# A change to a kernel

A Trainium2 kernel in raw Bass. Each change is traced through the code before it is run; then its result is given, and at the end why.

## The inputs

From the reference program:

~~~python
kernel_name = 'mk_gnn_ffn_d1_gnn_r32_7e50d7'
~~~

The reference program's inputs, by name, type and shape:

~~~text
x: float32 [3125, 256]
src: int32 [50000]
dst: int32 [50000]
L0_gnn_conv_weight: float32 [256, 256]
L0_gnn_conv_bias: float32 [256]
L0_gnn_self_weight: float32 [256, 256]
L0_gnn_bias: float32 [256]
L0_gnn_gamma: float32 [256]
L0_gnn_beta: float32 [256]
L0_ffn_gate_w: float32 [256, 8]
L0_ffn_gate_b: float32 [8]
L0_ffn_w1: float32 [8, 256, 1024]
L0_ffn_b1: float32 [8, 1024]
L0_ffn_w2: float32 [8, 1024, 256]
L0_ffn_b2: float32 [8, 256]
~~~

## The kernel

This version passes the check below. Parts that the changes do not touch are left out, as marked.

~~~python
from contextlib import ExitStack
from math import ceil
import concourse.bass as bass
from concourse import mybir
ALU = mybir.AluOpType
ACT = mybir.ActivationFunctionType
AX_X = mybir.AxisListType.X
F32 = mybir.dt.float32
F32R = mybir.dt.float32r
BF16 = mybir.dt.bfloat16
I32 = mybir.dt.int32
NT = 25
MARGIN = 4
BATCH = 8
DPG = 2
TB = 3
XG = 5
EPS = 1e-5
ROUND = 12582912.0
NOWHERE = 1.0e6
FLT_MAX = 3.4028234663852886e38
CAPACITY_FACTOR = 1.25
INFINITE = 1.0e4
LG = 4
T_BANKS = (5, 6, 7)
TURN = 3
E_BANKS = (4, 1)
L_BANKS = (2, 3)
def gnn_then_moe(nc, x, src, dst, conv_w, conv_b, self_w, self_b, gamma, beta,
                 gate_w, gate_b, w1, b1, w2, b2, out):
    N, D = x.shape
    E = src.shape[0]
    NX, _, F = w1.shape
    NP = N // NT
    NCH = E // NP
    CPT = NCH // NT
    WIN = CPT + 2 * MARGIN
    RING = 2 * CPT
    NB = WIN // BATCH
    KD = D // 128
    KF = F // 128
    CAP = max(1, ceil(CAPACITY_FACTOR * N / NX))
    SLOTS = 512
    SP4 = ceil(CAP / 4)
    SC = 4 * SP4
    TOK, PRB, RES = D, D + 1, D + 4
    ROW = RES + D
    GRP = 100
    NG = NCH // GRP
    HALVES = ((0, KD * F), (KD * F, KD * F + KF * D))
    BN_POOL = (1, 2, 3)
    ROUTES = ((0, 3 * LG), (3 * LG, NT))
    NQ = ceil(NT / LG)
    TX = NT // XG
    DC = NCH // (XG * DPG)
    NDEG = XG * DPG
    def owner(t):
        if t // TX == XG - 1:
            return "dve"
        return "pool" if t // TX >= 1 and t % TX >= 2 else "act"
    def h2_count(who, tiles):
        return sum(owner(t) == who for t in range(tiles))
    assert NT * NP == N and NCH * NP == E and CPT * NT == NCH and SC <= SLOTS
    assert WIN % BATCH == 0 and MARGIN * 2 == BATCH and NT % 2 == 1 and NX % 2 == 0
    table = nc.dram_tensor("message_table", (N, D), F32).ap()
    slots = nc.dram_tensor("dispatched_rows", (NX * SLOTS, ROW), F32).ap()
    with ExitStack() as ctx:
        def sb(name, shape, dt=F32):
            return ctx.enter_context(nc.sbuf_tensor(name, shape, dt))
        def sem(name):
            return ctx.enter_context(nc.semaphore(name))
        FB = 4
        part_a, part_b, part_c, part_d = 52 * 1024, NT * D * FB, RING * D * FB, 12 * 1024
        part_e = 2 * (KD * F + KF * D) * FB
        part_f = (KD * F + KF * D) * FB
        arena_at = ceil(nc.sbuf_base / 32) * 32
        sb("arena", [128, (part_a + part_b + part_c + part_d + part_e + part_f) // FB])
        class Part:
            def __init__(self, start, size):
                self.at, self.end = arena_at + start, arena_at + start + size
            def place(self, name, shape, dt=F32):
                size = 2 if dt == BF16 else 4
                for n in shape[1:]:
                    size *= n
                t = nc.alloc_sbuf_tensor_at(name, shape, dt, offset=self.at)
                self.at += ceil(size / 32) * 32
                assert self.at <= self.end, name
                return t
        starts = [0, part_a, part_a + part_b, part_a + part_b + part_c, part_a + part_b + part_c + part_d,
                  part_a + part_b + part_c + part_d + part_e]
        def part(n):
            return Part(starts[n], (part_a, part_b, part_c, part_d, part_e, part_f)[n])
        XY = part(0).place("XY", [NP, NT, ROW])
        Y = XY[:, :, 0:D]
        X = XY[:, :, RES:ROW]
        Z = part(1).place("Z", [NP, NT, D])
        G = part(2).place("G", [NP, RING, D])
        OH = part(3).place("OH", [NP, WIN, NP])
# ... lines 99 to 109 left out
        p = part(2)
        lgT = p.place("lgT", [NX, 2, LG * NP])
        t8a = p.place("t8a", [NP, NT, NX])
        t8b = p.place("t8b", [NP, NT, NX])
        raw = part(5).place("raw", [128, KD * F + KF * D])
        w_hi, w_lo = [], []
# ... lines 116 to 122 left out
        R = p.place("R", [SP4, 2, 4, D])
# ... lines 124 to 132 left out
        def w1_of(a):
            return a[:, 0:KD * F].rearrange("p (k f) -> p k f", k=KD)
        def w2_of(a):
            return a[:, KD * F:].rearrange("p (k d) -> p k d", k=KF)
        empty = sb("empty", [SP4, 1, ROW])
        ident = sb("ident", [128, 128])
# ... lines 139 to 163 left out
        std = sb("std", [NP, NT])
        rstd = sb("rstd", [NP, NT])
        nmr = sb("nmr", [NP, NT])
        rstd1 = sb("rstd1", [NP, NT])
        sqdeg = sb("sqdeg", [NT, NP])
# ... lines 169 to 175 left out
        bnr = sb("bnr", [NP, 4, D])
        lg = sb("lg", [NP, NT, NX])
        pick = sb("pick", [NP, NT, NX], BF16)
        v25 = sb("v25", [NP, 5, NT])
        slot_i = sb("slot_i", [NP, NT], I32)
        tok_i = sb("tok_i", [SP4, 2, 4], I32)
        PS = ctx.enter_context(nc.psum_tensor("PS", [128, 8, 512], F32))
# ... lines 183 to 215 left out
        out_init = sem("out_init")
        var2_ready, std2_ready, nmr_ready, h2_turned, h2T_ready = (
            sem(s) for s in ("var2_ready", "std2_ready", "nmr_ready", "h2_turned", "h2T_ready"))
        h2_ready = {who: sem(f"h2_ready_{who}") for who in ("act", "pool", "dve")}
        logits_done, logits_copied, logits_turned = (
            sem(s) for s in ("logits_done", "logits_copied", "logits_turned"))
        shifted, exped, picked, counted, slots_ready, probs_ready, scattered = (
            sem(s) for s in ("shifted", "exped", "picked", "counted", "slots_ready", "probs_ready", "scattered"))
        raw_ld = [sem(f"raw_ld{half}") for half in range(2)]
        w_hi_ready, w_lo_ready = sem("w_hi_ready"), sem("w_lo_ready")
# ... lines 226 to 232 left out
        NCONST = 10
        block = ctx.enter_context(nc.Block())
        def one(n):
            return bass.ds(n, 1)
        def hold(eng, s, n):
            eng.wait_ge(s, n)
            eng.sem_inc(passed, 1)
        def past(n):
            return n + 1
        def free(g, k):
            return TX * g + max(0, k - 1)
        @block.sync
        def _(sp):
            def edge_list(a):
                return a.rearrange("(k p j) -> p k j", k=NG, j=NP)
            sp.dma_start(erow[:, 0], edge_list(dst)).then_inc(dst_ld, 16)
            xt = x.rearrange("(t p) d -> p t d", p=NP)
# ... lines 250 to 253 left out
            def weights(e, first=False):
                sources = (w1[one(e)].rearrange("a (k p) f -> p (a k) f", p=128),
                           w2[one(e)].rearrange("a (k p) d -> p (a k) d", p=128))
                for half, (place, source) in enumerate(zip((w1_of(raw), w2_of(raw)), sources)):
                    if not first:
                        sp.wait_ge(w_hi_ready, 2 * e - 1 + half)
                        sp.wait_ge(w_lo_ready, 2 * e - 1 + half)
                    sp.dma_start(place, source).then_inc(raw_ld[half], 16)
            def load_rows(e, b):
                sp.dma_start(R[:, b], slots[bass.ds(e * SLOTS, SC), 0:D]
                             .rearrange("(p j) c -> p j c", j=4)).then_inc(r_ld[b], 16)
            def load_tail(e, b):
                sp.dma_start(tail[:, b], slots[bass.ds(e * SLOTS, SC), D:ROW]
                             .rearrange("(p j) c -> p j c", j=4)).then_inc(tail_ld[b], 16)
            weights(0, True)
            sp.wait_ge(consts, NCONST)
            for e in range(NX):
                sp.dma_start(slots[e * SLOTS:e * SLOTS + SC, :].rearrange("(p j) c -> p j c", j=4),
                             empty[:].to_broadcast([SP4, 4, ROW])).then_inc(empties_stored, 16)
            tt = table.rearrange("(t p) d -> p t d", p=NP)
            for g in range(XG):
# ... lines 275 to 287 left out
            sp.wait_ge(out_init, 16 * XG)
            sp.dma_start(b2row[:], b2.rearrange("(a e) d -> a e d", a=1).to_broadcast([SP4, NX, D])).then_inc(b2_ld, 16)
            def inputs(e, b):
                sp.wait_ge(r_turned, e - 1)
                load_rows(e, b)
                weights(e)
            def tokens(e, i, b):
                sp.wait_ge(y_ready, e - 1)
                load_tail(e, b)
                sp.wait_ge(placed[b], 64 * i)
                sp.sem_inc(yb_free, 1)
# ... lines 299 to 310 left out
        def _(pool):
# ... lines 312 to 344 left out
            pool.tensor_tensor(Y[:, a:z, :], Y[:, a:z, :],
                               dinv[:, a:z].unsqueeze(2).to_broadcast([NP, TX, D]), ALU.mult).then_inc(y_scaled[4], 1)
            pool.wait_ge(table_stored, 16 * XG)
            def gather_half(half, i):
# ... lines 349 to 385 left out
            for n, g in enumerate(BN_POOL):
                piece = Z[:, g * TX:(g + 1) * TX, :]
                pool.tensor_tensor(piece, piece, bnr[:, 2].unsqueeze(1).to_broadcast([NP, TX, D]),
                                   ALU.mult).then_inc(pool_step, 1)
                pool.wait_ge(pool_step, 4 + n)
                pool.tensor_tensor(piece, piece, bnr[:, 3].unsqueeze(1).to_broadcast([NP, TX, D]),
                                   ALU.add).then_inc(bn_part, 1)
            for t in range(NT):
                if owner(t) == "pool":
                    pool.wait_ge(nmr_ready, 2 + t // TX + 1)
                    pool.tensor_scalar(Y[:, t, :], X[:, t, :], rstd[:, t:t + 1], nmr[:, t:t + 1],
                                       ALU.mult, ALU.add).then_inc(h2_ready["pool"], 1)
            for n, (t0, t1) in enumerate(ROUTES):
                pool.wait_ge(slots_ready, n + 1)
                pool.wait_ge(probs_ready, n + 1)
                for who in h2_ready:
                    if h2_count(who, t1) > 0:
                        pool.wait_ge(h2_ready[who], h2_count(who, t1))
                for t in range(t0, t1):
                    if t == 0:
                        pool.wait_ge(empties_stored, 16 * NX)
                    pool.indirect_dma_start(
                        out=slots, out_offset=bass.IndirectOffsetOnAxis(ap=slot_i[:, t:t + 1], axis=0),
                        in_=XY[:, t, :], in_offset=None,
                        bounds_check=NX * SLOTS - 1, oob_is_err=False).then_inc(scattered, 16)
            pool.wait_ge(scattered, 16 * NT)
            pool.wait_ge(out_init, 16 * XG)
            def low_parts(e, b):
                for half, (a, z) in enumerate(HALVES):
                    hold(pool, w_hi_ready, 2 * e + half + 1)
                    pool.tensor_tensor(w_lo[b][:, a:z], raw[:, a:z], w_hi[b][:, a:z].bitcast(F32),
                                       ALU.subtract).then_inc(w_lo_ready, 1)
            def place_rows(e, b):
                hold(pool, y_ready, e + 1)
                for j in range(4):
                    pool.indirect_dma_start(
                        out=out, out_offset=bass.IndirectOffsetOnAxis(ap=tok_i[:, b, j:j + 1], axis=0),
                        in_=yb[:, b, j, :], in_offset=None,
                        bounds_check=N - 1, oob_is_err=False).then_inc(placed[b], 16)
# ... lines 425 to 432 left out
        def _(act):
# ... lines 434 to 436 left out
            for c, v in enumerate((conv_b, self_b, gamma, beta)):
                act.dma_start(rows[:, c], v.rearrange("(a d) -> a d", a=1).to_broadcast([NP, D])).then_inc(rows_ld, 16)
            act.dma_start(wg[:], gate_w.rearrange("(k p) e -> p k e", p=128)).then_inc(gate_ld, 16)
            act.dma_start(gb[:], gate_b.rearrange("(e a) -> e a", a=1)).then_inc(gate_ld, 16)
# ... lines 441 to 448 left out
            def copy_hT(g, k):
                act.wait_ge(h_turned, past(TX * g + k + 1))
                act.wait_ge(xw_done, past(free(g, k)))
                act.activation(hT[:, k % 2], PS[:, 3 + k % 2, 0:KD * NP].rearrange("p (k n) -> p k n", k=KD),
                               ACT.Copy).then_inc(hT_ready, 1)
            def copy_xw(g, k):
                act.wait_ge(xw_done, past(TX * g + k + 1))
                act.activation(Y[:, one(TX * g + k), :].rearrange("p a d -> p (a d)"), PS[0:NP, 5 + k % 2, 0:D],
                               ACT.Copy).then_inc(xw_copied, 1)
# ... lines 458 to 463 left out
            def layernorm(g, first, k):
                act.wait_ge(h_turned, past(TX * (g - 1) + k + 1))
                t = one(first + k)
                act.activation(h5[:, k], X[:, t, :].rearrange("p a d -> p (a d)"), ACT.Identity, bias=nmr[:, t],
                               scale=rstd[:, t]).then_inc(h_ready, 1)
            act.wait_ge(nmr_ready, 1)
            for k in range(TX):
                layernorm(XG, 0, k)
# ... lines 472 to 481 left out
            def stage(i, half, first=False):
                if not first:
                    for s in range(half * CPT, (half + 1) * CPT):
                        act.wait_ge(gathered[s], 16 * i)
                act.activation(idx[:, half * CPT:(half + 1) * CPT],
                               srcT[:, bass.ds(RING * i + half * CPT, CPT)], ACT.Copy).then_inc(idx_staged, 1)
            stage(0, 0, True)
            stage(0, 1, True)
            def copy_self(g, first, k):
                act.wait_ge(xw_done, past(TX * g + k + 1))
                act.activation(Z[:, one(first + k), :].rearrange("p a d -> p (a d)"), PS[0:NP, 5 + k % 2, 0:D],
                               ACT.Copy).then_inc(xw_copied, 1)
            def second_lap(g, first, last=False):
                for k in range(TX):
                    copy_hT(g, k)
                    if k >= 1:
                        copy_self(g, first, k - 1)
                    if not last:
                        layernorm(g + 1, first + TX, k)
                copy_self(g, first, TX - 1)
            with act.Fori(XG, 2 * XG - 1) as g:
                second_lap(g, TX * (g - XG))
            second_lap(2 * XG - 1, NT - TX, last=True)
            def high_parts(e, b):
                for half, (a, z) in enumerate(HALVES):
                    act.wait_ge(raw_ld[half], 16 * (e + 1))
                    act.activation(w_hi[b][:, a:z], raw[:, a:z], ACT.Copy).then_inc(w_hi_ready, 1)
            def square(t, b, done):
                act.wait_ge(dev_ready, t + 1)
                act.activation(dev[:, b, 1], dev[:, b, 0], ACT.Square).then_inc(done, 1)
            def two_squares(i):
                stage(i, 0)
                square(2 * i - 2, 0, squared)
                stage(i, 1)
                square(2 * i - 1, 1, squared)
            two_squares(1)
            act.wait_ge(missed, 1)
            high_parts(0, 0)
            with act.Fori(2, NT // 2) as i:
                two_squares(i)
            stage(NT // 2, 0)
            square(NT - 3, 0, squared)
            square(NT - 2, 1, squared)
            square(NT - 1, 0, squared)
            act.wait_ge(flag_ready, 1)
            late = act.value_load(flag[0:1, 0:1], min_val=0, max_val=E)
            with act.If(late > 0):
                with act.Fori(0, NT) as t:
                    act.wait_ge(fx_dev, t + 1)
                    act.activation(dev[:, 0, 1], dev[:, 0, 0], ACT.Square).then_inc(fx_squared, 1)
            act.wait_ge(bn_scale, 1)
            act.activation(bnr[:, 1], bnr[:, 0], ACT.Sqrt, bias=eps[0:NP, 0:1]).then_inc(bnstd, 1)
            act.wait_ge(gate_ld, 32)
            def copy_h2T(t):
                act.wait_ge(h2_turned, t + 1)
                if t >= TB:
                    act.wait_ge(logits_done, t - TB + 1)
                act.activation(hT[:, t % TB], PS[:, T_BANKS[t % TB], 0:KD * NP].rearrange("p (k n) -> p k n", k=KD),
                               ACT.Copy).then_inc(h2T_ready, 1)
            def copy_logits(q):
                n = min(LG, NT - LG * q)
                act.wait_ge(logits_done, LG * q + n)
                if q >= 2:
                    act.wait_ge(logits_turned, q - 1)
                act.activation(lgT[:, q % 2, 0:n * NP], PS[0:NX, E_BANKS[q % 2], 0:n * NP], ACT.Identity,
                               bias=gb[:]).then_inc(logits_copied, 1)
            def copy_tile(t):
                copy_h2T(t)
                if t % LG == AFTER - 1 and t >= LG:
                    copy_logits(t // LG - 1)
            AFTER = 2
            for g in range(XG):
                act.wait_ge(var2_ready, g + 1)
                act.activation(std[:, g * TX:(g + 1) * TX], mv[:, g * TX:(g + 1) * TX, 1], ACT.Sqrt,
                               bias=eps[0:NP, 0:1]).then_inc(std2_ready, 1)
                if g >= 1:
                    for t in range((g - 1) * TX, g * TX):
                        copy_tile(t)
                if g < XG - 1:
                    act.wait_ge(nmr_ready, 2 + g + 1)
                for t in range(g * TX, (g + 1) * TX):
                    if owner(t) == "act":
                        act.activation(Y[:, t, :], X[:, t, :], ACT.Identity, bias=nmr[:, t:t + 1],
                                       scale=rstd[:, t:t + 1]).then_inc(h2_ready["act"], 1)
            def exp_part(n):
                t0, t1 = ROUTES[n]
                act.wait_ge(shifted, n + 1)
                act.activation(t8b[:, t0:t1], t8a[:, t0:t1], ACT.Exp).then_inc(exped, 1)
            for t in range((XG - 1) * TX, NT):
                copy_tile(t)
                if t == NT - 1 - TURN:
                    exp_part(0)
            for q in range(NQ - 2, NQ):
                copy_logits(q)
            exp_part(1)
            act.wait_ge(b1_ready, 1)
            def high_rows(e):
                act.wait_ge(r_turned, e + 1)
                act.activation(buf_hi[:], PS[:, 0:KD, 0:SC], ACT.Copy).then_inc(buf_hi_ready, 1)
            def hidden(e):
                for f in range(KF):
                    act.wait_ge(hid_done, KF * e + f + 1)
                    act.wait_ge(hid_lo_ready, past(KF * e + f - 1) if f >= 2 else past(KF * e))
                    act.activation(hid[:, f % 2], PS[:, 2 + f % 2, 0:SC], ACT.Relu,
                                   bias=b1c[:, one(KF * e + f)]).then_inc(hid_relu, 1)
                    act.wait_ge(hid_relu, KF * e + f + 1)
                    act.wait_ge(ffn_done, past(e))
                    act.activation(hid_hi[:, f], hid[:, f % 2], ACT.Copy).then_inc(hid_hi_ready, 1)
            high_rows(0)
            act.wait_ge(scattered, 16 * NT)
            act.wait_ge(out_init, 16 * XG)
            hidden(0)
            high_parts(1, 1)
            high_rows(1)
            with act.Fori(1, NX // 2) as i:
                for b in range(2):
                    hidden(2 * i - 1 + b)
                    high_rows(2 * i + b)
                    high_parts(2 * i + b, b)
            hidden(NX - 1)
        @block.tensor
        def _(pe):
            for s in (h_turned, xw_done, ffn_done):
                pe.sem_inc(s, 1)
            pe.sem_inc(deg_counted, DPG)
            pe.wait_ge(ident_ready, 1)
            idn = ident[0:NP, 0:NP]
            def turn_edges(which):
                pe.wait_ge(erow_conv, which + 1)
                for k in range(NG):
                    mm = pe.transpose(PS[0:NP, which, k * GRP:(k + 1) * GRP], erow_f[:, which, k],
                                      ident[0:GRP, 0:GRP])
                mm.then_inc(erow_turned, 1)
            turn_edges(0)
            def turn_h(g, k):
                pe.wait_ge(h_ready, TX * g + k + 1)
                pe.wait_ge(hT_ready, past(free(g, k)))
                for c in range(KD):
                    mm = pe.transpose(PS[:, 3 + k % 2, c * NP:(c + 1) * NP], h5[:, k, c * 128:(c + 1) * 128], idn)
                mm.then_inc(h_turned, 1)
            def times_w(g, k, which):
                pe.wait_ge(hT_ready, past(TX * g + k + 1))
                pe.wait_ge(xw_copied, past(free(g, k)))
                for c in range(KD):
                    mm = pe.matmul(PS[0:NP, 5 + k % 2, 0:D], hT[:, k % 2, c], wcs[:, c, which * D:(which + 1) * D],
                                   start=(c == 0), stop=(c == KD - 1))
                mm.then_inc(xw_done, 1)
            def count(g, b):
                pe.wait_ge(onehot_deg, DPG * g + b + 1)
                for k in range(DC):
                    mm = pe.matmul(PS[0:NT, 2, 0:NP], onq[:, b, :, k], onr[:, b, :, k],
                                   start=False, stop=False, skip_group_check=True)
                mm.then_inc(deg_counted, 1)
# ... lines 635 to 672 left out
            def sum_dev(t, b, ready, stop=False):
                pe.wait_ge(ready, t + 1)
                for c in range(2):
                    mm = pe.matmul(PS[0:NP, 2 + c, 0:D], ones[:], dev[:, b, c], start=False, stop=stop,
                                   skip_group_check=True)
                return mm
            def zero_sums():
                for c in range(2):
                    pe.matmul(PS[0:NP, 2 + c, 0:D], nought[:], rows[:, 0], start=True, stop=False,
                              skip_group_check=True)
# ... lines 683 to 688 left out
            def two_tiles(i):
                aggregate(2 * i, 0, -MARGIN, 0, WIN, i)
                sum_dev(2 * i - 2, 0, squared).then_inc(dev_summed, 1)
                aggregate(2 * i + 1, 1, half, 0, WIN, i)
                sum_dev(2 * i - 1, 1, squared).then_inc(dev_summed, 1)
            two_tiles(1)
            pe.wait_ge(missed, 1)
            pe.matmul(PS[0:1, 7, 0:1], ones[:, 0:1], missing[:], start=True, stop=True).then_inc(missed_sum, 1)
            with pe.Fori(2, NT // 2) as i:
                two_tiles(i)
            aggregate(NT - 1, 0, -MARGIN, 0, CPT + MARGIN, NT // 2)
            sum_dev(NT - 3, 0, squared).then_inc(dev_summed, 1)
            sum_dev(NT - 2, 1, squared).then_inc(dev_summed, 1)
            sum_dev(NT - 1, 0, squared, stop=True).then_inc(dev_summed, 1)
            pe.wait_ge(flag_ready, 1)
            late = pe.value_load(flag[0:1, 0:1], min_val=0, max_val=E)
            with pe.If(late > 0):
                with pe.Fori(0, NCH) as c:
                    with pe.Fori(0, NT) as t:
                        pe.wait_ge(fx_gathered, 16 * (c + 1))
                        pe.wait_ge(fx_onehot, NT * c + t + 1)
                        pe.matmul(PS[0:NP, 4, 0:D], OH[:, 0], G[:, 0, :], start=True, stop=True).then_inc(fx_mm, 1)
                zero_sums()
                with pe.Fori(0, NT) as t:
                    sum_dev(t, 0, fx_squared).then_inc(fx_summed, 1)
            pe.wait_ge(gate_ld, 32)
            def turn_h2(t):
                pe.wait_ge(h2_ready[owner(t)], h2_count(owner(t), t + 1))
                if t >= TB:
                    pe.wait_ge(h2T_ready, t - TB + 1)
                for k in range(KD):
                    mm = pe.transpose(PS[:, T_BANKS[t % TB], k * NP:(k + 1) * NP], Y[:, t, k * 128:(k + 1) * 128], idn)
                mm.then_inc(h2_turned, 1)
            def logits(t):
                q, n = t // LG, t % LG
                pe.wait_ge(h2T_ready, t + 1)
                if n == 0 and q >= 2:
                    pe.wait_ge(logits_copied, q - 1)
                for k in range(KD):
                    mm = pe.matmul(PS[0:NX, E_BANKS[q % 2], n * NP:(n + 1) * NP], wg[:, k], hT[:, t % TB, k],
                                   start=(k == 0), stop=(k == KD - 1))
                mm.then_inc(logits_done, 1)
            def turn_logits(q):
                pe.wait_ge(logits_copied, q + 1)
                for t in range(LG * q, min(NT, LG * (q + 1))):
                    mm = pe.transpose(PS[0:NP, L_BANKS[t >= ROUTES[1][0]], t * NX:(t + 1) * NX],
                                      lgT[:, q % 2, (t % LG) * NP:(t % LG + 1) * NP], ident[0:NX, 0:NX])
                mm.then_inc(logits_turned, 1)
            def count_tokens(n):
                t0, t1 = ROUTES[n]
                pe.wait_ge(picked, n + 1)
                counts = PS[0:NP, 0, 0:NT * NX].rearrange("p (t e) -> p t e", e=NX)
                pe.matmul(counts[:, t0:t1], upper[:], pick[:, t0:t1], start=True, stop=False, skip_group_check=True)
                for t in range(t1 - 1):
                    a = max(t + 1, t0)
                    mm = pe.matmul(counts[:, a:t1], ones_bf[:], pick[:, t].unsqueeze(1).to_broadcast([NP, t1 - a, NX]),
                                   start=False, stop=(t == t1 - 2), skip_group_check=True)
                mm.then_inc(counted, 1)
            for t in range(NT):
                turn_h2(t)
                if t >= TB - 1:
                    done = t - TB + 1
                    logits(done)
                    if done % LG == 2 and done >= LG:
                        turn_logits(done // LG - 1)
                if t == NT - 1 - TURN:
                    count_tokens(0)
            for t in range(NT - TB + 1, NT):
                logits(t)
            for q in range(NQ - 2, NQ):
                turn_logits(q)
            count_tokens(1)
            def turn_rows(e, i, b):
                pe.wait_ge(r_ld[b], 16 * (i + 1))
                for j in range(4):
                    for k in range(KD):
                        mm = pe.transpose(PS[:, k, j * SP4:(j + 1) * SP4], R[:, b, j, k * 128:(k + 1) * 128],
                                          ident[0:SP4, 0:SP4])
                mm.then_inc(r_turned, 1)
            def hidden(e, b):
                pe.wait_ge(buf_hi_ready, e + 1)
                pe.wait_ge(buf_lo_ready, e + 1)
                pe.wait_ge(w_hi_ready, 2 * e + 1)
                pe.wait_ge(w_lo_ready, 2 * e + 1)
                h, l = w1_of(w_hi[b]), w1_of(w_lo[b])
                for f in range(KF):
                    cols = slice(f * 128, (f + 1) * 128)
                    if f >= 2:
                        pe.wait_ge(hid_relu, KF * e + f - 1)
                    for k in range(KD):
                        pe.matmul(PS[:, 2 + f % 2, 0:SC], h[:, k, cols], buf_hi[:, k], start=(k == 0), stop=False)
                        pe.matmul(PS[:, 2 + f % 2, 0:SC], h[:, k, cols], buf_lo[:, k], start=False, stop=False)
                        mm = pe.matmul(PS[:, 2 + f % 2, 0:SC], l[:, k, cols], buf_hi[:, k],
                                       start=False, stop=(k == KD - 1))
                    mm.then_inc(hid_done, 1)
            def results(e, b):
                pe.wait_ge(w_hi_ready, 2 * e + 2)
                pe.wait_ge(w_lo_ready, 2 * e + 2)
                pe.wait_ge(y_copied, past(4 * e))
                h, l = w2_of(w_hi[b]), w2_of(w_lo[b])
                for f in range(KF):
                    pe.wait_ge(hid_lo_ready, past(KF * e + f + 1))
                    for j in range(4):
                        cols = slice(j * SP4, (j + 1) * SP4)
                        o = PS[0:SP4, 4 + j, 0:D]
                        pe.matmul(o, hid_hi[:, f, cols], h[:, f], start=(f == 0), stop=False)
                        pe.matmul(o, hid_hi[:, f, cols], l[:, f], start=False, stop=False)
                        mm = pe.matmul(o, hid_lo[:, f, cols], h[:, f], start=False, stop=(f == KF - 1))
                mm.then_inc(ffn_done, 1)
            turn_rows(0, 0, 0)
            hidden(0, 0)
            turn_rows(1, 0, 1)
            results(0, 0)
            with pe.Fori(1, NX // 2) as i:
                hidden(2 * i - 1, 1)
                turn_rows(2 * i, i, 0)
                results(2 * i - 1, 1)
                hidden(2 * i, 0)
                turn_rows(2 * i + 1, i, 1)
                results(2 * i, 0)
            hidden(NX - 1, 1)
            results(NX - 1, 1)
        @block.vector
        def _(dve):
            done = [0]
            def link(ins):
                done[0] += 1
                ins.then_inc(dve_step, 1)
                dve.wait_ge(dve_step, done[0])
            def flat(a):
                return a.rearrange("p a d -> p (a d)")
            for s in (y_copied, hid_lo_ready):
                dve.sem_inc(s, 1)
# ... lines 822 to 824 left out
            def layer_stats(g, ready):
                for t in range(g * TX, (g + 1) * TX):
                    ins = dve.bn_stats(stats[:, t], X[:, t, :])
                link(ins)
                for t in range(g * TX, (g + 1) * TX):
                    ins = dve.bn_aggr(mv[:, t], stats[:, t])
                ins.then_inc(ready, 1)
            def layer_rstd(g, root):
                dve.wait_ge(root, g + 1)
                return dve.reciprocal(rstd[:, g * TX:(g + 1) * TX], std[:, g * TX:(g + 1) * TX])
            for g in range(XG):
                dve.wait_ge(x_ld[g], 16)
                layer_stats(g, var_ready)
                if g == 0:
                    dve.wait_ge(erow_turned, 1)
                    link(dve.tensor_copy(dstT[:], PS[0:NP, 0, 0:NCH]))
                    link(dve.tensor_scalar(qf[:], dstT[:], 1.0 / NP, 0.5 / NP - 0.5, ALU.mult, ALU.add))
                    link(dve.tensor_scalar(rf[:], qf[:], ROUND, None, ALU.add))
                    link(dve.tensor_scalar(qf[:], rf[:], ROUND, None, ALU.subtract))
                    dve.tensor_copy(q_bf[:], qf[:])
                    link(dve.scalar_tensor_tensor(out=r_bf[:], in0=qf[:], scalar=-float(NP), in1=dstT[:],
                                                  op0=ALU.mult, op1=ALU.add))
                if g == 1:
                    dve.wait_ge(src_ld, 16)
# ... lines 849 to 853 left out
            dve.wait_ge(rstd_ready, NT)
            dve.scalar_tensor_tensor(out=nmr[:], in0=mv[:, :, 0], scalar=-1.0, in1=rstd[:], op0=ALU.mult,
                                     op1=ALU.mult).then_inc(nmr_ready, 1)
            dve.tensor_scalar(rstd1[:], rstd[:], 1.0, None, ALU.add).then_inc(nmr_ready, 1)
            def layernorm(g, first):
                dve.wait_ge(h_turned, past(TX * g))
                for k in range(TX):
                    dve.tensor_scalar(h5[:, k], flat(X[:, one(first + k), :]), mv[:, one(first + k), 0],
                                      rstd[:, one(first + k)], ALU.subtract, ALU.mult).then_inc(h_ready, 1)
            with dve.Fori(0, XG) as g:
                layernorm(g, TX * g)
                for b in range(DPG):
                    dve.wait_ge(deg_counted, DPG * g + b + 1)
                    c = bass.ds(DC * (DPG * g + b), DC)
                    dve.tensor_tensor(onq[:, b], q_bf[:, c].unsqueeze(1).to_broadcast([NP, NT, DC]), lanes[:, 0:NT],
                                      ALU.is_equal)
                    dve.tensor_tensor(onr[:, b], r_bf[:, c].unsqueeze(1).to_broadcast([NP, NP, DC]), lanes[:],
                                      ALU.is_equal).then_inc(onehot_deg, 1)
            dve.wait_ge(degsqrt_turned, 1)
            dve.reciprocal(dinv[:], PS[0:NP, 0, 0:NT]).then_inc(dinv_ready, 1)
            dve.wait_ge(dinv_ready, 1)
            dve.wait_ge(xw_copied, past(NT))
            for g in range(2):
                a, z = g * TX, (g + 1) * TX
                dve.tensor_tensor(Y[:, a:z, :], Y[:, a:z, :], dinv[:, a:z].unsqueeze(2).to_broadcast([NP, TX, D]),
                                  ALU.mult).then_inc(y_scaled[g], 1)
            def onehot_tile(t, par, skip, end, first=False):
                n = end - skip
                dve.tensor_scalar(dloc[:, par, skip:end], dstT[:, bass.ds(CPT * t - MARGIN + skip, n)],
                                  tile0[:, one(t)], None, ALU.subtract).then_inc(dloc_ready, 1)
                dve.wait_ge(dloc_ready, t + 1)
                for b in range(NB):
                    if not first:
                        dve.wait_ge(batch_done, NB * (t - 1) + b + 1)
                    for k in range(max(skip, b * BATCH), min(end, (b + 1) * BATCH)):
                        ins = dve.tensor_scalar(OH[:, k], lane[:], dloc[:, par, k:k + 1], None, ALU.is_equal)
                    ins.then_inc(onehots, 1)
            onehot_tile(0, 0, MARGIN, WIN, first=True)
            dve.wait_ge(nmr_ready, 2)
            dve.wait_ge(rows_ld, 64)
            link(dve.tensor_tensor(bnr[:, 0], rows[:, 0], rows[:, 1], ALU.add))
            with dve.Fori(XG, 2 * XG) as g:
                first = TX * (g - XG)
                dve.wait_ge(h_ready, TX * (g + 1))
                for k in range(TX):
                    t = one(first + k)
                    ins = dve.tensor_scalar(flat(X[:, t, :]), flat(X[:, t, :]), rstd1[:, t], nmr[:, t],
                                            ALU.mult, ALU.add)
                ins.then_inc(xh_ready, 1)
                dve.wait_ge(xw_copied, past(TX * (g + 1)))
                piece = Z[:, bass.ds(first, TX), :]
                dve.tensor_tensor(piece, piece, bnr[:, 0].unsqueeze(1).to_broadcast([NP, TX, D]), ALU.add) \
                   .then_inc(z_biased, 1)
            for g in range(XG):
                dve.wait_ge(y_scaled[g], TX if g in (2, 3) else 1)
            dve.wait_ge(z_biased, XG)
            def own_messages(t):
                dve.scalar_tensor_tensor(out=flat(Z[:, one(t), :]), in0=flat(Y[:, one(t), :]), scalar=dinv[:, one(t)],
                                         in1=flat(Z[:, one(t), :]), op0=ALU.mult, op1=ALU.add).then_inc(own_added, 1)
            def finish_tile(t, par):
                dve.wait_ge(own_added, t + 1)
                dve.wait_ge(batch_done, NB * (t + 1))
                dve.scalar_tensor_tensor(out=flat(Z[:, one(t), :]), in0=PS[0:NP, par, 0:D], scalar=dinv[:, one(t)],
                                         in1=flat(Z[:, one(t), :]), op0=ALU.mult, op1=ALU.add).then_inc(z_done, 1)
            def deviate(t, b, first=False):
                if not first:
                    dve.wait_ge(dev_summed, t - 1)
                dve.tensor_tensor(dev[:, b, 0], flat(Z[:, one(t), :]), shift[:], ALU.subtract).then_inc(dev_ready, 1)
            dve.memset(nought[:], 0.0)
            link(dve.memset(XY[:, :, D:RES], 0.0))
            link(dve.tensor_copy(XY[:, :, TOK], tokid[:]))
            own_messages(0)
            onehot_tile(1, 1, 0, WIN)
# ... lines 927 to 940 left out
            link(dve.tensor_tensor(qf[:], dstT[:], hi[:], ALU.is_ge))
            link(dve.tensor_tensor(rf[:], rf[:], qf[:], ALU.add))
            dve.reduce_sum(missing[:], rf[:], axis=AX_X).then_inc(missed, 1)
            link(dve.scalar_tensor_tensor(out=qf[:], in0=dstT[:], scalar=1.0, in1=rf[:], op0=ALU.add, op1=ALU.mult))
            link(dve.tensor_scalar(qf[:], qf[:], -1.0, None, ALU.add))
            dve.wait_ge(missed_sum, 1)
            dve.tensor_copy(flag[:], PS[0:1, 7, 0:1]).then_inc(flag_ready, 1)
# ... lines 948 to 964 left out
            deviate(NT - 2, 1)
            finish_tile(NT - 1, 0)
            dve.wait_ge(z_done, NT)
            deviate(NT - 1, 0)
            late = dve.value_load(flag[0:1, 0:1], min_val=0, max_val=E)
            with dve.If(late > 0):
                with dve.Fori(0, NCH) as c:
                    dve.tensor_scalar(fx_loc[:], tile0[:], -1.0, qf[:, one(c)], ALU.mult, ALU.add) \
                       .then_inc(fx_located, 1)
                    dve.tensor_copy(fx_idx[:], srcT[:, one(c)]).then_inc(fx_staged, 1)
                    with dve.Fori(0, NT) as t:
                        dve.wait_ge(fx_located, c + 1)
                        dve.tensor_scalar(OH[:, 0], lane[:], fx_loc[:, one(t)], None, ALU.is_equal) \
                           .then_inc(fx_onehot, 1)
                        dve.wait_ge(fx_mm, NT * c + t + 1)
                        dve.scalar_tensor_tensor(out=flat(Z[:, one(t), :]), in0=PS[0:NP, 4, 0:D],
                                                 scalar=dinv[:, one(t)], in1=flat(Z[:, one(t), :]),
                                                 op0=ALU.mult, op1=ALU.add).then_inc(fx_added, 1)
                        dve.wait_ge(fx_added, NT * c + t + 1)
                dve.wait_ge(dev_summed, NT)
                with dve.Fori(0, NT) as t:
                    dve.tensor_tensor(dev[:, 0, 0], flat(Z[:, one(t), :]), shift[:], ALU.subtract).then_inc(fx_dev, 1)
                    hold(dve, fx_summed, t + 1)
            dve.wait_ge(dev_summed, NT)
            link(dve.tensor_scalar(bnr[:, 3], PS[0:NP, 2, 0:D], 1.0 / N, None, ALU.mult))
            dve.tensor_tensor(shift[:], shift[:], bnr[:, 3], ALU.add)
            link(dve.tensor_tensor(bnr[:, 2], bnr[:, 3], bnr[:, 3], ALU.mult))
            dve.scalar_tensor_tensor(out=bnr[:, 0], in0=PS[0:NP, 3, 0:D], scalar=1.0 / N, in1=bnr[:, 2],
                                     op0=ALU.mult, op1=ALU.subtract).then_inc(bn_scale, 1)
            dve.wait_ge(bnstd, 1)
            link(dve.reciprocal(bnr[:, 2], bnr[:, 1]))
            link(dve.tensor_tensor(bnr[:, 2], bnr[:, 2], rows[:, 2], ALU.mult))
            link(dve.tensor_tensor(bnr[:, 3], shift[:], bnr[:, 2], ALU.mult))
            dve.tensor_tensor(bnr[:, 3], rows[:, 3], bnr[:, 3], ALU.subtract).then_inc(bn_rows, 1)
            dve.wait_ge(bn_rows, 1)
            def layer_norms(g):
                link(layer_rstd(g, std2_ready))
                a, z = g * TX, (g + 1) * TX
                dve.scalar_tensor_tensor(out=nmr[:, a:z], in0=mv[:, a:z, 0], scalar=-1.0, in1=rstd[:, a:z],
                                         op0=ALU.mult, op1=ALU.mult).then_inc(nmr_ready, 1)
            def scale_and_shift(g):
                piece = Z[:, g * TX:(g + 1) * TX, :]
                link(dve.tensor_tensor(piece, piece, bnr[:, 2].unsqueeze(1).to_broadcast([NP, TX, D]), ALU.mult))
                link(dve.tensor_tensor(piece, piece, bnr[:, 3].unsqueeze(1).to_broadcast([NP, TX, D]), ALU.add))
            scale_and_shift(0)
            for g in range(XG):
                a, z = g * TX, (g + 1) * TX
                if g in BN_POOL:
                    dve.wait_ge(bn_part, g - BN_POOL[0] + 1)
                dve.scalar_tensor_tensor(out=X[:, a:z, :], in0=Z[:, a:z, :], scalar=0.0, in1=X[:, a:z, :],
                                         op0=ALU.max, op1=ALU.add).then_inc(x2_ready, 1)
                dve.wait_ge(x2_ready, g + 1)
                layer_stats(g, var2_ready)
                if g >= 1:
                    layer_norms(g - 1)
                if g == 1:
                    scale_and_shift(XG - 1)
            layer_norms(XG - 1)
            dve.wait_ge(nmr_ready, 2 + XG)
            for t in range(NT):
                if owner(t) == "dve":
                    dve.tensor_scalar(Y[:, t, :], X[:, t, :], rstd[:, t:t + 1], nmr[:, t:t + 1],
                                      ALU.mult, ALU.add).then_inc(h2_ready["dve"], 1)
            counts = PS[0:NP, 0, 0:NT * NX].rearrange("p (t e) -> p t e", e=NX)
            def route(n):
                t0, t1 = ROUTES[n]
                nt = t1 - t0
                best, total, chosen, place, lost = (v25[:, c, t0:t1] for c in range(5))
                def wide(a):
                    return a.unsqueeze(2).to_broadcast([NP, nt, NX])
                logit = PS[0:NP, L_BANKS[n], 0:NT * NX].rearrange("p (t e) -> p t e", e=NX)[:, t0:t1]
                work, picks = lg[:, t0:t1], pick[:, t0:t1]
                dve.wait_ge(logits_turned, ceil(t1 / LG))
                link(dve.tensor_reduce(best, logit, AX_X, ALU.max))
                dve.tensor_tensor(t8a[:, t0:t1], logit, wide(best), ALU.subtract).then_inc(shifted, 1)
                link(dve.tensor_tensor(work, logit, wide(best), ALU.is_equal))
                link(dve.tensor_tensor(work, work, rank[:, t0:t1], ALU.mult))
                link(dve.tensor_reduce(chosen, work, AX_X, ALU.max))
                dve.tensor_tensor(picks, work, wide(chosen), ALU.is_equal).then_inc(picked, 1)
                dve.wait_ge(picked, n + 1)
                dve.wait_ge(counted, n + 1)
                link(dve.tensor_tensor(work, counts[:, t0:t1], picks, ALU.mult))
                link(dve.tensor_reduce(place, work, AX_X, ALU.add))
                dve.tensor_scalar(lost, place, float(CAP), NOWHERE, ALU.is_gt, ALU.mult)
                link(dve.scalar_tensor_tensor(out=place, in0=chosen, scalar=-float(SLOTS), in1=place,
                                              op0=ALU.mult, op1=ALU.add))
                dve.scalar_tensor_tensor(out=slot_i[:, t0:t1], in0=place, scalar=float(NX * SLOTS - 1), in1=lost,
                                         op0=ALU.add, op1=ALU.add).then_inc(slots_ready, 1)
            def probabilities(n):
                t0, t1 = ROUTES[n]
                dve.wait_ge(exped, n + 1)
                link(dve.tensor_reduce(v25[:, 1, t0:t1], t8b[:, t0:t1], AX_X, ALU.add))
                dve.reciprocal(XY[:, t0:t1, PRB], v25[:, 1, t0:t1]).then_inc(probs_ready, 1)
            for n in range(len(ROUTES)):
                route(n)
                probabilities(n)
            def low_rows(e):
                dve.wait_ge(buf_hi_ready, e + 1)
                dve.tensor_tensor(buf_lo[:], PS[:, 0:KD, 0:SC], buf_hi[:].bitcast(F32),
                                  ALU.subtract).then_inc(buf_lo_ready, 1)
            def low_hidden(e):
                for f in range(KF):
                    dve.wait_ge(hid_hi_ready, KF * e + f + 1)
                    dve.tensor_tensor(hid_lo[:, f], hid[:, f % 2], hid_hi[:, f].bitcast(F32),
                                      ALU.subtract).then_inc(hid_lo_ready, 1)
            base, LINKS = done[0], 7
            def take_results(e, b):
                dve.wait_ge(ffn_done, past(e + 1))
                dve.wait_ge(yb_free, e + 1)
                for j in range(4):
                    dve.tensor_tensor(yb[:, b, j], PS[0:SP4, 4 + j, 0:D], flat(b2row[:, one(e), :]),
                                      ALU.add).then_inc(y_copied, 1)
            def finish(e, i, b):
                n = 0
                def then(ins):
                    nonlocal n
                    n += 1
                    ins.then_inc(dve_step, 1)
                    hold(dve, dve_step, LINKS * e + (base + n))
                hold(dve, tail_ld[b], 16 * (i + 1))
                dve.tensor_copy(tok_i[:, b], tail[:, b, :, TOK - D])
                dve.wait_ge(y_copied, past(4 * e + 4))
                for j in range(4):
                    ins = dve.tensor_scalar(yb[:, b, j], yb[:, b, j], tail[:, b, j, PRB - D:PRB - D + 1], None,
                                            ALU.mult)
                then(ins)
                y = yb[:, b].rearrange("p j d -> p (j d)")
                then(dve.tensor_scalar(fin_a[:], y, FLT_MAX, None, ALU.is_le))
                then(dve.scalar_tensor_tensor(out=fin_b[:], in0=y, scalar=-FLT_MAX, in1=fin_a[:],
                                              op0=ALU.is_ge, op1=ALU.subtract))
                then(dve.tensor_scalar(fin_b[:], fin_b[:], INFINITE, None, ALU.mult))
                then(dve.scalar_tensor_tensor(out=fin_a[:].bitcast(I32), in0=y, scalar=-FLT_MAX, in1=fin_a[:],
                                              op0=ALU.is_ge, op1=ALU.mult))
                then(dve.copy_predicated(fin_b[:], fin_a[:].bitcast(I32), y))
                then(dve.tensor_tensor(yb[:, b], fin_b[:].rearrange("p (j d) -> p j d", j=4),
                                       tail[:, b, :, RES - D:ROW - D], ALU.add))
                dve.sem_inc(y_ready, 1)
                assert n == LINKS
            low_rows(0)
            low_hidden(0)
            low_rows(1)
            dve.wait_ge(b2_ld, 16)
            with dve.Fori(1, NX // 2) as i:
                take_results(2 * i - 2, 0)
                low_hidden(2 * i - 1)
                low_rows(2 * i)
                finish(2 * i - 2, i - 1, 0)
                take_results(2 * i - 1, 1)
                low_hidden(2 * i)
                low_rows(2 * i + 1)
                finish(2 * i - 1, i - 1, 1)
            take_results(NX - 2, 0)
            low_hidden(NX - 1)
# ... lines 1118 to 1120 left out
INPUTS = ["x", "src", "dst", "L0_gnn_conv_weight", "L0_gnn_conv_bias", "L0_gnn_self_weight", "L0_gnn_bias",
          "L0_gnn_gamma", "L0_gnn_beta", "L0_ffn_gate_w", "L0_ffn_gate_b", "L0_ffn_w1", "L0_ffn_b1",
          "L0_ffn_w2", "L0_ffn_b2"]
def kernel(**inputs):
# ... lines 1125 to 1129 left out
    for name in INPUTS:
        a = np.ascontiguousarray(inputs[name])
        arrays[f"in_{name}"] = a
        args.append(nc.dram_tensor(f"in_{name}", a.shape, mybir.dt.from_np(a.dtype), kind="ExternalInput").ap())
    shape = arrays["in_x"].shape
    args.append(nc.dram_tensor("out", shape, F32, kind="ExternalOutput").ap())
    gnn_then_moe(nc, *args)
    r = run_bass_kernel_spmd(nc, [arrays], core_ids=[0])
    return r.results[0]["out"]
~~~

## The check

Each version is built for the chip and then run in the instruction-level simulator with its race detector on. The run must end, and the outputs must be finite and agree with the reference within bounds. A version can fail by a data race, a semaphore race, a deadlock, NaN or inf, wrong values, a read of memory that it has not written, or a refusal by the build. The simulator fills memory that was never written with NaN and refuses most reads of bytes that still belong to an earlier tile.

## Change 1, to the kernel above

~~~diff
--- before.py
+++ after.py
@@ -23,7 +23,7 @@
 INFINITE = 1.0e4
 LG = 4
 T_BANKS = (5, 6, 7)
-TURN = 3
+TURN = 2
 E_BANKS = (4, 1)
 L_BANKS = (2, 3)
 def gnn_then_moe(nc, x, src, dst, conv_w, conv_b, self_w, self_b, gamma, beta,
@@ -549,7 +549,7 @@
                 copy_h2T(t)
                 if t % LG == AFTER - 1 and t >= LG:
                     copy_logits(t // LG - 1)
-            AFTER = 2
+            AFTER = 1
             for g in range(XG):
                 act.wait_ge(var2_ready, g + 1)
                 act.activation(std[:, g * TX:(g + 1) * TX], mv[:, g * TX:(g + 1) * TX, 1], ACT.Sqrt,
@@ -749,7 +749,7 @@
                 if t >= TB - 1:
                     done = t - TB + 1
                     logits(done)
-                    if done % LG == 2 and done >= LG:
+                    if done % LG == 1 and done >= LG:
                         turn_logits(done // LG - 1)
                 if t == NT - 1 - TURN:
                     count_tokens(0)
@@ -1019,19 +1019,12 @@
                     layer_norms(g - 1)
                 if g == 1:
                     scale_and_shift(XG - 1)
-            layer_norms(XG - 1)
-            dve.wait_ge(nmr_ready, 2 + XG)
-            for t in range(NT):
-                if owner(t) == "dve":
-                    dve.tensor_scalar(Y[:, t, :], X[:, t, :], rstd[:, t:t + 1], nmr[:, t:t + 1],
-                                      ALU.mult, ALU.add).then_inc(h2_ready["dve"], 1)
             counts = PS[0:NP, 0, 0:NT * NX].rearrange("p (t e) -> p t e", e=NX)
-            def route(n):
+            def choose(n):
                 t0, t1 = ROUTES[n]
-                nt = t1 - t0
-                best, total, chosen, place, lost = (v25[:, c, t0:t1] for c in range(5))
+                best, chosen = v25[:, 0, t0:t1], v25[:, 1, t0:t1]
                 def wide(a):
-                    return a.unsqueeze(2).to_broadcast([NP, nt, NX])
+                    return a.unsqueeze(2).to_broadcast([NP, t1 - t0, NX])
                 logit = PS[0:NP, L_BANKS[n], 0:NT * NX].rearrange("p (t e) -> p t e", e=NX)[:, t0:t1]
                 work, picks = lg[:, t0:t1], pick[:, t0:t1]
                 dve.wait_ge(logits_turned, ceil(t1 / LG))
@@ -1041,6 +1034,10 @@
                 link(dve.tensor_tensor(work, work, rank[:, t0:t1], ALU.mult))
                 link(dve.tensor_reduce(chosen, work, AX_X, ALU.max))
                 dve.tensor_tensor(picks, work, wide(chosen), ALU.is_equal).then_inc(picked, 1)
+            def place(n):
+                t0, t1 = ROUTES[n]
+                chosen, place, lost = (v25[:, c, t0:t1] for c in range(1, 4))
+                work, picks = lg[:, t0:t1], pick[:, t0:t1]
                 dve.wait_ge(picked, n + 1)
                 dve.wait_ge(counted, n + 1)
                 link(dve.tensor_tensor(work, counts[:, t0:t1], picks, ALU.mult))
@@ -1053,11 +1050,20 @@
             def probabilities(n):
                 t0, t1 = ROUTES[n]
                 dve.wait_ge(exped, n + 1)
-                link(dve.tensor_reduce(v25[:, 1, t0:t1], t8b[:, t0:t1], AX_X, ALU.add))
-                dve.reciprocal(XY[:, t0:t1, PRB], v25[:, 1, t0:t1]).then_inc(probs_ready, 1)
-            for n in range(len(ROUTES)):
-                route(n)
-                probabilities(n)
+                link(dve.tensor_reduce(v25[:, 4, t0:t1], t8b[:, t0:t1], AX_X, ALU.add))
+                dve.reciprocal(XY[:, t0:t1, PRB], v25[:, 4, t0:t1]).then_inc(probs_ready, 1)
+            choose(0)
+            layer_norms(XG - 1)
+            dve.wait_ge(nmr_ready, 2 + XG)
+            for t in range(NT):
+                if owner(t) == "dve":
+                    dve.tensor_scalar(Y[:, t, :], X[:, t, :], rstd[:, t:t + 1], nmr[:, t:t + 1],
+                                      ALU.mult, ALU.add).then_inc(h2_ready["dve"], 1)
+            place(0)
+            probabilities(0)
+            choose(1)
+            place(1)
+            probabilities(1)
             def low_rows(e):
                 dve.wait_ge(buf_hi_ready, e + 1)
                 dve.tensor_tensor(buf_lo[:], PS[:, 0:KD, 0:SC], buf_hi[:].bitcast(F32),
~~~

### Trace

Step 1. The hunks, in order.
- `TURN` goes from 3 to 2. The tile after which PE runs `count_tokens(0)` and ACT runs `exp_part(0)` moves from 21 to 22.
- `AFTER` goes from 2 to 1. ACT's `copy_tile(t)` calls `copy_logits(t // LG - 1)` at t % 4 == 0, not 1. This touches `lgT`, PSUM banks 4 and 1, `logits_done`, `logits_turned` and `logits_copied`.
- On PE, `turn_logits(done // LG - 1)` moves from done % 4 == 2 to done % 4 == 1. This touches banks 2 and 3, `logits_copied` and `logits_turned`.
- On DVE, `layer_norms(XG - 1)` and the dve-owned tiles move after the first part of routing. `route` is split into `choose` and `place`, with rows of `v25` as scratch.
- `probabilities` uses `v25[:, 4]`. The new order is choose(0), layer_norms(4), dve tiles, place(0), probabilities(0), choose(1), place(1), probabilities(1).

Step 2. Constants. NT = 25, XG = 5, so TX = 5. LG = 4, TB = 3, NQ = 7, ROUTES = (0,12), (12,25). From `owner`: tiles 0 to 4 are act; 5, 6 act and 7, 8, 9 pool; 10, 11 act and 12, 13, 14 pool; 15, 16 act and 17, 18, 19 pool; 20 to 24 dve.

Step 3. `TURN` = 2. `count_tokens(0)` sits on PE at t = 22, after `turn_h2(22)` and `logits(20)`. It waits for `picked` >= 1, which choose(0) supplies. `turn_h2(22)` needs dve tile 22, which DVE issues after choose(0) and before `place(0)` waits for `counted`. There is no cycle here if choose(0) completes.

Step 4. Can choose(0) complete before `layer_norms(4)`? It waits for `logits_turned` >= ceil(12/4) = 3, so PE must run `turn_logits(2)`. The new condition gives done = 13, t = 15. `turn_h2(15)` needs ten act tiles (0-4, 5, 6, 10, 11, 15). ACT makes tile 15 in its g = 3 trip after `nmr_ready` >= 6, and the sixth increment is that of `layer_norms(3)`, issued in DVE's g = 4 trip before choose(0). So the reordering itself asks nothing of group 4.

Step 5. The `AFTER` hunk by hand on ACT. In `for g in range(XG)`:
- g = 0: std for group 0, then `act.wait_ge(nmr_ready, 2 + g + 1)` = 3, then Y tiles 0 to 4. `h2_ready["act"]` reaches 5.
- g = 1: std for group 1, then `copy_tile(t)` for t = 0 to 4, and only after those the Y tiles 5 and 6.

In `copy_tile(4)` the test `t % LG == AFTER - 1 and t >= LG` is now 0 == 0 and 4 >= 4, which is true. ACT therefore runs `copy_logits(0)`: n = 4, `act.wait_ge(logits_done, LG * q + n)` = 4. With the old value the first such t was 5, reached in the g = 2 trip.

Step 6. When does PE bring `logits_done` to 4? The loop runs `turn_h2(t)` first and then `logits(t - 2)`. PE t = 2 gives logits(0), t = 3 logits(1), t = 4 logits(2), so `logits_done` = 3. The fourth increment is that of logits(3), at t = 5, behind `turn_h2(5)`. That call opens with `pe.wait_ge(h2_ready[owner(t)], h2_count(owner(t), t + 1))`: owner(5) is act because 5 % 5 = 0, and h2_count("act", 6) = 6.

Step 7. Could the sixth `h2_ready["act"]` come from elsewhere? The only printed increment is the ACT activation in the group loop, one per act tile. Tile 5 belongs to the g = 1 part that stands after `copy_tile(4)`. ACT stands at `wait_ge(logits_done, 4)` with the value 3, and PE stands at `wait_ge(h2_ready act, 6)` with the value 5. Each needs what the other would issue next. The Trainium skill's PSUM page calls the ScalarE queue strict FIFO, and says TensorE matmuls start in program order, so neither reaches its later instruction. `logits_done` is incremented only in `logits`. This cycle does not depend on timing.

Step 8. Does the cycle exist in the kernel before the change? There `copy_logits(0)` comes at t = 5 in the g = 2 trip, after tiles 5 and 6 have been written; PE passes `turn_h2(5)` and issues logits(3). The old placement was clear of it.

Step 9. What else follows from the stop? PE never reaches `turn_logits(0)`, now at done = 5, t = 7. DVE gets through its g loop and then stays at choose(0), waiting for `logits_turned` 3. Pool waits for `slots_ready`. SP sits behind `scattered` and later semaphores in lines partly left out, so nothing else frees ACT or PE.

Step 10. A second fault past the stop. For t = 24, 24 % 4 = 0, so `copy_tile(24)` calls `copy_logits(5)`; the tail `for q in range(NQ - 2, NQ)` then calls q = 5 and q = 6. Group 5 is copied twice and `logits_copied` would reach 8. PE's `turn_logits(6)` waits for 7, which the second copy of group 5 can meet before group 6 is in `lgT[:, 0]`. This would be a premature read, but it lies far beyond the cycle. On PE, done = 5, 9, 13, 17, 21 give groups 0 to 4 once each, and the tail gives 5 and 6.

Step 11. The split of `route`. `choose` writes `v25` rows 0 and 1. `place` unpacks rows 1, 2, 3 as chosen, place and lost, so `chosen` is the same row. `probabilities` uses row 4, away from all of them. The name `place` inside the function is a local and does not disturb the later call `place(1)`. `work` and `picks` are the same slices in both functions, and `wide` is used only within `choose`.

Step 12. Banks for the earlier choose(0). It reads bank 2. PE's turns of tiles 0 to 11 write bank 2, and `logits_turned` >= 3 covers them. Tiles from 12 on go to bank 3, because `L_BANKS[t >= ROUTES[1][0]]` selects it. Logits go to banks 4 and 1, and the h2 turns to 5, 6, 7. The early read shares no bank with later PE work.

Step 13. Weighing. The DVE split and reordering hold. The moved logits copy does not: at t = 4 ACT waits for logits(3), which PE issues only after tile 5, which ACT writes only after that wait. The stop is certain on every schedule and comes before the double copy of group 5. The forecast is that the run stops with ACT and PE waiting on each other.

Verdict before the run: it deadlocks (chance of passing: 2 in 100).

### Result

The version deadlocked.

~~~text
DeadlockException: Deadlock detected!
simulate(): machine quiescent with 27 timeline(s) still parked — deadlock:
  core 0 I-127: parked on SemWait { wait: SyncWait { sync_type: semaphore, id: 205, ant_name: Some("x2_ready"), wait_mode: sem_ge_imm, wait_value: Some(5), wait_reg: None }, receive_overhead_ns: 0 }
  core 0 I-1329: parked on SemWait { wait: SyncWait { sync_type: semaphore, id: 215, ant_name: Some("logits_done"), wait_mode: sem_ge_imm, wait_value: Some(4), wait_reg: None }, receive_overhead_ns: 8 }
  core 0 I-2494: parked on SemWait { wait: SyncWait { sync_type: semaphore, id: 212, ant_name: Some("h2_ready_act"), wait_mode: sem_ge_imm, wait_value: Some(6), wait_reg: None }, receive_overhead_ns: 12 }
  core 0 I-4383: parked on SemWait { wait: SyncWait { sync_type: semaphore, id: 208, ant_name: Some("std2_ready"), wait_mode: sem_ge_imm, wait_value: Some(3), wait_reg: None }, receive_overhead_ns: 7 }
[cut]
~~~

## Trying a fix

Step 7 found it: `logits_done` 4 is ACT's wait, `h2_ready_act` 6 PE's. Against step 9, DVE stops earlier: `std2_ready` 3 is its wait in `layer_norms(2)`. `AFTER` = 2 puts the copy behind tile 5 and also ends step 10's double copy. The message is cut.

~~~diff
--- before.py
+++ after.py
@@ -550,5 +550,5 @@
                 if t % LG == AFTER - 1 and t >= LG:
                     copy_logits(t // LG - 1)
-            AFTER = 1
+            AFTER = 2
             for g in range(XG):
                 act.wait_ge(var2_ready, g + 1)
~~~

Copies of groups 0 to 4 now come at t = 5, 9, 13, 17, 21, and the tail adds 5 and 6 once each. PE's earlier turns at t = 7, 11, 15, 19, 23 need only those copies. choose(0) needs the turn at t = 15, whose inputs precede `layer_norms(4)`. `TURN` and the split stay. What remains is a race in the earlier choose(0) through left-out lines, which seems unlikely. Chance of passing: 92 in 100.

The patched version passed the check.

The run confirms that the cycle is gone and that the DVE reordering, `TURN = 2` and PE's earlier turns pass together. It does not prove any of them alone, and the patched version was not run on a chip. The patch cures the fault and gives up only the earlier logits copy. Writing each trip's act tiles before its copies, with group 5 dropped from the tail, could keep it; that was not run.

## Why change 1 failed

An in-order engine cannot wait for an increment that depends on its own later instruction. The waits in the code decide this; the PSUM page gives the orders, strict FIFO for ScalarE and program order for matmuls. Before the change, `AFTER = 2` protected the same lines. A chip would hang too, since the waits are real semaphore waits.

The trace in hindsight. The forecast was right, and steps 5 to 7 decided it.

Step 9 is false in "DVE gets through its g loop and then stays at choose(0)": DVE stops inside that loop, in the g = 3 trip. It is also false in "Pool waits for `slots_ready`": pool tile 12 needs `nmr_ready` >= 2 + 2 + 1 = 5, while `layer_norms(0)` and `layer_norms(1)` bring it to 4. Its words that SP sits behind `scattered` seem false too. The message shows a wait for `x2_ready` 5, and the stops of ACT, PE, DVE and Pool are other waits, so this one is probably SP's, in left-out lines. The end of the step, that nothing else frees ACT or PE, still holds.

Step 12 goes too far in "The early read shares no bank with later PE work": PE's expert `hidden` later writes `PS[:, 2 + f % 2, 0:SC]`, which includes bank 2. That write is still ordered after the read: it waits for `buf_hi_ready`, which ACT increments only after `exp_part(1)` has waited for `shifted` >= 2, and DVE issues that increment in choose(1).

The second fault in step 10 recounts correctly (six copies plus two make 8), but no run reached it, and the patched version does not have it. The pass of the patched version bears out the DVE reordering of steps 4, 11 and 12 in the simulator.

To carry over. When a wait is moved earlier in an engine's program, count which increment it then waits for, and check that this increment does not need, directly or through other engines, an instruction that the waiting engine issues later. Check also that the last trip does not repeat work the tail already does.
